# A change to a kernel

A Trainium2 kernel in raw Bass. Each change is traced through the code before it is run; then its result is given, and at the end why.

## The inputs

From the reference program:

~~~python
kernel_name = 'mk_dlrm_tower_d1_rec_r8_e086f3'
~~~

The reference program's inputs, by name, type and shape:

~~~text
dense_ctx: float32 [512, 16]
ids: int32 [512, 39]
tbl_0: float32 [125000, 16]
tbl_1: float32 [12500, 16]
tbl_2: float32 [12500, 16]
tbl_3: float32 [12500, 16]
tbl_4: float32 [1000, 16]
tbl_5: float32 [12500, 16]
tbl_6: float32 [1000, 16]
tbl_7: float32 [12500, 16]
tbl_8: float32 [125000, 16]
tbl_9: float32 [1250, 16]
tbl_10: float32 [1000, 16]
tbl_11: float32 [12500, 16]
tbl_12: float32 [1250, 16]
tbl_13: float32 [1250, 16]
tbl_14: float32 [1250, 16]
tbl_15: float32 [125000, 16]
tbl_16: float32 [1250, 16]
tbl_17: float32 [1250, 16]
tbl_18: float32 [1000, 16]
tbl_19: float32 [1250, 16]
tbl_20: float32 [1000, 16]
tbl_21: float32 [12500, 16]
tbl_22: float32 [12500, 16]
tbl_23: float32 [1250, 16]
tbl_24: float32 [1000, 16]
tbl_25: float32 [1250, 16]
tbl_26: float32 [12500, 16]
tbl_27: float32 [1000, 16]
tbl_28: float32 [1000, 16]
tbl_29: float32 [12500, 16]
tbl_30: float32 [12500, 16]
tbl_31: float32 [1250, 16]
tbl_32: float32 [12500, 16]
tbl_33: float32 [1000, 16]
tbl_34: float32 [12500, 16]
tbl_35: float32 [1000, 16]
tbl_36: float32 [12500, 16]
tbl_37: float32 [125000, 16]
tbl_38: float32 [1250, 16]
W_top1: float32 [400, 512]
b_top1: float32 [512]
W_top2: float32 [512, 256]
b_top2: float32 [256]
W_top3: float32 [256, 1]
L0_rec_f0: float32 [1521, 128]
L0_rec_f1: float32 [4992, 128]
L0_rec_f2: float32 [4992, 128]
~~~

## The kernel

This version passes the check below. Parts that the changes do not touch are left out, as marked.

~~~python
from contextlib import ExitStack
import numpy as np
import concourse.bass as bass
from concourse import mybir
BATCH, FIELDS, DIM, CROSS, CONTEXT = 512, 39, 16, 128, 16
HIDDEN1, HIDDEN2 = 512, 256
P = 128
GROUPS = P // FIELDS
GF = GROUPS * FIELDS
SPT = P // DIM
SPS = SPT * GROUPS
TILES = BATCH // SPT
STEPS = -(-TILES // GROUPS)
LAST_TILES = TILES - (STEPS - 1) * GROUPS
SHIFTS = (FIELDS + 1) // 2
PAIR_CHUNKS = -(-SHIFTS // GROUPS)
AGAIN = PAIR_CHUNKS * GROUPS - 1
FCOLS = FIELDS + 1
YF = 4
Y_CHUNKS = -(-FIELDS // YF)
Y_BANKS = 5
W1_PIECES = 6
W1_COLS = FIELDS * CROSS // W1_PIECES
FIRST_CHUNKS = 3
FIRST_GATHERS = -(-SPT // GROUPS)
FIRST_COLS = FIRST_GATHERS * GROUPS * DIM
FIRST_IDS = GROUPS * FIRST_GATHERS
WARM_UP = 23
SHIFTED = (FIELDS + PAIR_CHUNKS - 1) * GROUPS
S_BUFS = (PAIR_CHUNKS + 1) * GROUPS * P // BATCH
W2_FIELDS = 3
MLP_LOADS = 12
W2_WHOLE = 6
W2_EVERY = (FIELDS - W2_WHOLE) // W2_WHOLE
W2_LOADS = [W2_WHOLE // W2_FIELDS, 6, FIELDS // W2_FIELDS]
INIT_V, INIT_G, MULT_V, ADD_V, ADD_G = range(5)
KIND = [INIT_V, INIT_G, MULT_V, ADD_V, ADD_G, MULT_V, ADD_V, ADD_G, MULT_V, ADD_V]
SLOT = {c: i for i, c in enumerate(c for c in range(Y_CHUNKS) if KIND[c] in (ADD_V, ADD_G))}
def chunk_fields(c):
    return min(YF, FIELDS - c * YF)
PRODUCTS = sum(k != MULT_V for k in KIND)
PRODUCTS_TO = [sum(k != MULT_V for k in KIND[:c + 1]) for c in range(Y_CHUNKS)]
V_STEPS = [chunk_fields(c) if KIND[c] == MULT_V else 1 if KIND[c] == ADD_V else 0
           for c in range(Y_CHUNKS)]
V_OPS_TO = [sum(V_STEPS[:c + 1]) for c in range(Y_CHUNKS)]
V_OPS = V_OPS_TO[-1]
G_OPS_TO = [sum(k == ADD_G for k in KIND[:c + 1]) for c in range(Y_CHUNKS)]
G_OPS = G_OPS_TO[-1]
AT_ROWS = 2
AT_MULTIPLY = [2, 3, 5, 8, 11, 14, 17]
AT_SUM = [7, 10, 13, 16, 19, 22, 25]
AT_R0 = 29
AT_ROWS_FIRST = 16
AT_MULTIPLY_FIRST = [20, 21, 22, 23, 24, 25, 26]
AT_SUM_FIRST = [22, 23, 24, 25, 26, 27, 28]
AT_MULTIPLY_SECOND = [5, 6, 8, 10, 12, 14, 17]
AT_SUM_SECOND = [9, 11, 13, 15, 17, 20, 23]
FIRST_ADDS_AT = {5: 4, 8: 7}
TILE_ROWS_AT = {2: 1, 4: 2}
TILE_SPREAD_AT = {2: 1, 11: 2}
TILE_SPREAD_ON_AT = {3: 1, 12: 2}
TILE_PAIRS_AT = {3: 1, 13: 2}
TILE_PAIRS_ON_AT = {4: 1, 14: 2}
TILE_SUMS_AT = {6: 1, 15: 2}
TILE_SUMS_ON_AT = {7: 1, 17: 2}
def multiplies_at(s):
    if isinstance(s, int) and s < 2:
        return AT_MULTIPLY_SECOND if s else AT_MULTIPLY_FIRST
    return AT_MULTIPLY
def rows_at(s):
    return AT_ROWS_FIRST if isinstance(s, int) and s == 0 else AT_ROWS
def is_first(s):
    return isinstance(s, int) and s == 0
def sums_at(s):
    if isinstance(s, int) and s < 2:
        return AT_SUM_SECOND if s else AT_SUM_FIRST
    return AT_SUM
PAIR_BUFS = 3
GATHERS_BEGUN = 4
GATHERS_AT = [(4, 5), (6,), (7,), (0,), (1, 2), (3,)]
FIRST_GATHERS_AT = [
    [[(1, tuple(range(SPT)))], [], [(2, (0, 1, 2, 3))], [(2, (4, 5))], [(2, (6, 7))], []],
    [[(3, (0, 1))], [(3, (2, 3))], [(3, (4, 5))], [(3, (6, 7))], [(4, (0, 1))], [(4, (2, 3))]],
]
AT_FOLD, AT_X2 = 2, 3
AT_S = 8
R1_LATE = 2
def program(nc, ids, offsets, table, identity, spread, w0_upper, w0_lower, w1, w2, dense, wt1,
            wt1_context, bt1, wt2, bt2, wt3, out):
    f32, f32r, i32 = mybir.dt.float32, mybir.dt.float32r, mybir.dt.int32
    ALU, ACT, AX = mybir.AluOpType, mybir.ActivationFunctionType, mybir.AxisListType
    ctx = ExitStack()
    with ctx:
        def sb(name, shape, dtype):
            return ctx.enter_context(nc.sbuf_tensor(name, shape, dtype))
        def ps(name):
            return ctx.enter_context(nc.psum_tensor(name, [P, 512], f32))
        def sem(name):
            return ctx.enter_context(nc.semaphore(name))
# ... lines 100 to 102 left out
        identity_sb = sb("identity_sb", [GF, GF], f32)
        w0 = sb("w0", [GF, PAIR_CHUNKS * CROSS], f32)
        pairs = sb("pairs", [GF, PAIR_BUFS, GROUPS * P], f32)
        w1_hi = sb("w1_hi", [P, FIELDS * CROSS], f32r)
        with ExitStack() as until_layer_2:
            w1_lo = until_layer_2.enter_context(
                nc.sbuf_tensor("w1_lo", [P, FIELDS * CROSS], f32r))
        with ExitStack() as until_w2_rounded:
            w2_raw = until_w2_rounded.enter_context(
                nc.sbuf_tensor("w2_raw", [P, FIELDS * CROSS], f32))
        w2_lo = sb("w2_lo", [P, FIELDS * CROSS], f32r)
        w2_hi = w1_hi
        w2_whole = sb("w2_whole", [P, W2_WHOLE * CROSS], f32)
        wt1_sb = sb("wt1_sb", [P, 3, HIDDEN1], f32)
        wt1_context_raw = sb("wt1_context_raw", [3 * CONTEXT, HIDDEN1], f32)
        wt1_context_parts = sb("wt1_context_parts", [3 * CONTEXT, HIDDEN1], f32r)
        wt2_sb = sb("wt2_sb", [P, HIDDEN1 // P, HIDDEN2], f32)
        wt3_sb = sb("wt3_sb", [P, HIDDEN2 // P], f32)
        bt1_sb = sb("bt1_sb", [P, HIDDEN1 // P], f32)
        bt2_sb = sb("bt2_sb", [P, HIDDEN2 // P], f32)
# ... lines 123 to 125 left out
        gathered = sb("gathered", [GF, 2, P], f32)
        x0_rows = sb("x0_rows", [P, 2, GROUPS, FCOLS], f32)
        x0_diag = sb("x0_diag", [P, 2, GROUPS, SPT * FCOLS], f32)
        x1_hi = sb("x1_hi", [P, 2, GROUPS * P], f32r)
        x1_lo = sb("x1_lo", [P, 2, GROUPS * P], f32r)
        prod = sb("prod", [P, len(SLOT), YF * CROSS], f32)
        acc_v = sb("acc_v", [P, 2, YF * CROSS], f32)
        acc_g = sb("acc_g", [P, 2, YF * CROSS], f32)
        x2 = sb("x2", [P, 2, CROSS], f32)
        r0 = sb("r0", [P, BATCH], f32)
        r2 = sb("r2", [P, BATCH], f32)
        with ExitStack() as until_rounded:
            S = until_rounded.enter_context(nc.sbuf_tensor("S", [P, FCOLS, BATCH], f32))
        s_lo = sb("s_lo", [P, FCOLS, BATCH], f32r)
        S_flat = S[:, :, :].rearrange("p f b -> p (f b)")
# ... lines 141 to 150 left out
        with ExitStack() as early:
            def sb_early(name, shape, dtype):
                return early.enter_context(nc.sbuf_tensor(name, shape, dtype))
# ... lines 154 to 164 left out
        scratch = [nc.dram_tensor(f"x0_scratch{i}", [FIELDS + AGAIN, GROUPS * P], f32).ap()
# ... lines 166 to 171 left out
        rep_ready = sem("rep_ready")
        w1_loaded = [sem(f"w1_loaded{i}") for i in range(W1_PIECES)]
        mlp_loaded = sem("mlp_loaded")
        w2_loaded = [sem(f"w2_loaded{i}") for i in range(len(W2_LOADS) - 1)]
        rows_known = sem("rows_known")
        rows_taken = sem("rows_taken")
        gather_done = [sem("gather_done0"), sem("gather_done1")]
# ... lines 179 to 188 left out
        g_op = sem("g_op")
        ones_set = sem("ones_set")
        w0_ready = sem("w0_ready")
        w1_hi_ready = sem("w1_hi_ready")
        w1_lo_ready = sem("w1_lo_ready")
        transposed = sem("transposed")
        transposed_first = sem("transposed_first")
        rows_copied = sem("rows_copied")
        pairs_ready = sem("pairs_ready")
        pairs_used = sem("pairs_used")
# ... lines 199 to 203 left out
        v_op = sem("v_op")
        folded = sem("folded")
        x2_ready = sem("x2_ready")
        s_made = sem("s_made")
# ... lines 208 to 217 left out
        def loads_to(s):
            return s * 2 * 16 - 16
        def gathers_to(par, pair):
            return (pair + par) * SPT * 16
        def tile_parts(s):
            return s + GROUPS
        def writes_to(par, pair):
            return (pair + par) * 2 * 16
        def pair_rows(c):
            return GF
        def wait(engine, semaphore, value):
            if not isinstance(value, int) or value > 0:
                engine.wait_ge(semaphore, value)
        def y_bank(c):
            return y_ps[c % Y_BANKS]
        def rep_bank(t):
            return (y_ps[0] if t == 0 else s_ps)[0:GF, 0:P]
        def shifted_place(c):
            if c < FIRST_CHUNKS:
                return s_ps[0:GF, (c + 1) * P:(c + 2) * P]
            return rows_ps[0:GF, (c - FIRST_CHUNKS) * P:(c - FIRST_CHUNKS + 1) * P]
        def wait_chunk_used(engine, c, n):
            if KIND[c] == MULT_V:
                wait(engine, v_op, n * V_OPS + V_OPS_TO[c])
            else:
                wait(engine, prod_ready, n * PRODUCTS + PRODUCTS_TO[c])
        def tiles_of(s):
            return LAST_TILES if isinstance(s, int) and s == STEPS - 1 else GROUPS
        def has(s, ahead):
            return not isinstance(s, int) or s + ahead < STEPS
        def run_steps(engine, step, last_pairs=1):
            step(0, 0, 0)
            step(1, 1, 0)
            with engine.Fori(1, STEPS // 2 - last_pairs) as k:
                step(k * 2, 0, k)
                step(k * 2 + 1, 1, k)
            for s in range(STEPS - 2 * last_pairs, STEPS):
                step(s, s % 2, s // 2)
        block = ctx.enter_context(nc.Block())
        @block.sync
        def _(sp):
# ... lines 259 to 267 left out
                sp.dma_start(w1_raw[:, i * cols:(i + 1) * cols],
                             w1[:, i * cols:(i + 1) * cols]).then_inc(w1_loaded[i], 16)
            def load_later():
                for dst, src in ((wt1_sb[:, :, :], wt1), (wt2_sb[:, :, :], wt2),
                                 (wt3_sb[:, :], wt3), (bt1_sb[:, :], bt1), (bt2_sb[:, :], bt2),
                                 (w2_whole[:, :], w2[:, 0:W2_WHOLE * CROSS])):
                    sp.dma_start(dst, src).then_inc(mlp_loaded, 16)
                for i in range(3):
                    rows = slice(i * CONTEXT, (i + 1) * CONTEXT)
                    sp.dma_start(wt1_context_raw[rows, :], wt1_context).then_inc(mlp_loaded, 16)
                    sp.dma_start(dense_raw[rows, :], dense).then_inc(mlp_loaded, 16)
            def to_scratch_and_back(s, par, pair):
                sp.wait_ge(gather_done[par], gathers_to(par, pair))
# ... lines 281 to 304 left out
            def diag(s, par, pair):
                sp.wait_ge(rows_copied, tile_parts(s))
                sp.sem_inc(sp_waits_over, 1)
                wait(sp, s_made, (s - 1) * GROUPS)
                sp.sem_inc(sp_waits_over, 1)
                for b in range(SPT):
                    rows = slice(b * DIM, (b + 1) * DIM)
                    sp.dma_start(x0_diag[rows, par, :, b * FCOLS:(b + 1) * FCOLS],
                                 x0_rows[rows, par, :, :]).then_inc(diag_loaded[par], 16)
# ... lines 314 to 326 left out
            diag(STEPS - 1, 1, STEPS // 2 - 1)
            sp.wait_ge(y_for_scalar, TILES * PRODUCTS)
            sp.wait_ge(y_for_vector, TILES * (Y_CHUNKS - PRODUCTS))
            for i in range(len(W2_LOADS) - 1):
                cols = slice(W2_LOADS[i] * W2_FIELDS * CROSS, W2_LOADS[i + 1] * W2_FIELDS * CROSS)
                sp.dma_start(w2_raw[:, cols], w2[:, cols]).then_inc(w2_loaded[i], 16)
            sp.wait_ge(y_ready, 1)
            sp.dma_start(out, y_sb[:, :]).then_inc(out_written, 16)
            sp.wait_ge(out_written, 16)
        @block.gpsimd
        def _(gp):
            def take_rows(s, par, pair):
                wait(gp, gather_done[par], gathers_to(par, pair - 1))
                gp.sem_inc(waits_over, 1)
                nc.gpsimd.tensor_copy(
                    rows_now[:, par, :],
                    rows_sb[:, bass.ds(s * SPT + FIRST_IDS - SPT, SPT)]).then_inc(rows_taken, 1)
            def gather(s, par, pair, which):
                gp.wait_ge(rows_taken, s)
                wait(gp, transposed, s - 2)
                wait(gp, scratch_written[par], writes_to(par, pair - 1))
                gp.sem_inc(waits_over, 1)
                for r in which:
                    nc.gpsimd.indirect_dma_start(
                        out=gathered[:, par, r * DIM:(r + 1) * DIM], out_offset=None, in_=table,
                        in_offset=bass.IndirectOffsetOnAxis(ap=rows_now[:, par, r:r + 1], axis=0),
                    ).then_inc(gather_done[par], 16)
            def add(s, par, t, c):
                n, tp = s * GROUPS + t, (par * GROUPS + t) % 2
                width = chunk_fields(c) * CROSS
                gp.wait_ge(prod_ready, n * PRODUCTS + PRODUCTS_TO[c])
                wait(gp, g_op, n * G_OPS + G_OPS_TO[c] - 1)
                nc.gpsimd.tensor_tensor(acc_g[:, tp, 0:width], acc_g[:, tp, 0:width],
                                        prod[:, SLOT[c], 0:width], ALU.add).then_inc(g_op, 1)
            def step(s, par, pair):
                for t in range(tiles_of(s)):
                    for i, c in enumerate(c for c in range(Y_CHUNKS) if KIND[c] == ADD_G):
                        if i < 2:
                            at = t * 2 + i
                            if isinstance(s, int) and s < 2:
                                for of, which in FIRST_GATHERS_AT[s][at]:
                                    if which[0] == 0:
                                        take_rows(of, of % 2, of // 2)
                                    gather(of, of % 2, of // 2, which)
                            elif GATHERS_AT[at][0] >= GATHERS_BEGUN:
                                if has(s, 2):
                                    gather(s + 2, par, pair + 1, GATHERS_AT[at])
                            elif has(s, 3):
                                if GATHERS_AT[at][0] == 0:
                                    take_rows(s + 3, 1 - par, pair + 1 + par)
                                gather(s + 3, 1 - par, pair + 1 + par, GATHERS_AT[at])
                        if not is_first(s) or t > 0:
                            add(s, par, t, c)
            gp.wait_ge(ids_loaded, 32)
            nc.gpsimd.tensor_tensor(rows_sb[:, :], ids_sb[:, :],
                                    offsets_sb[:, :].to_broadcast(
                                        [GF, FIRST_IDS + (STEPS - 1) * SPT]),
                                    ALU.add).then_inc(rows_known, 1)
            gp.wait_ge(rows_known, 1)
            for r in range(FIRST_IDS):
                nc.gpsimd.indirect_dma_start(
# ... lines 388 to 390 left out
                if r == FIRST_GATHERS - 1:
                    gp.sem_inc(first_begun, 1)
            run_steps(gp, step, 2)
            for i in range(W2_LOADS[0], FIELDS // W2_FIELDS):
                cols = slice(i * W2_FIELDS * CROSS, (i + 1) * W2_FIELDS * CROSS)
                gp.wait_ge(w2_hi_ready, i - W2_LOADS[0] + 1)
                nc.gpsimd.tensor_tensor(
                    w2_lo[:, cols], w2_raw[:, cols],
                    w2_hi[:, cols], ALU.subtract).then_inc(w2_lo_ready, 1)
        @block.scalar
        def _(act):
            def copy_rows(s, par, pair):
                tiles = tiles_of(s)
                act.wait_ge(transposed, s)
                wait(act, v_op, (s - 1) * GROUPS * V_OPS)
                wait(act, diag_loaded[par], pair * SPT * 16)
                nc.scalar.activation(
                    x0_rows[:, par, 0:tiles, 0:FIELDS],
                    rows_ps[:, 0:GF].rearrange("p (f t) -> p t f", t=GROUPS)[:, 0:tiles, :],
                    ACT.Copy).then_inc(rows_copied, 1)
            def round_x1(s, par):
                width = tiles_of(s) * P
                act.wait_ge(pairs_used, s * PAIR_CHUNKS)
                nc.scalar.activation(x1_hi[:, par, 0:width], x1_ps[:, 0:width],
                                     ACT.Copy).then_inc(x1_hi_ready, 1)
            def copy_rep(t):
                act.wait_ge(x0_spread, t * 3 + (1 if t == 0 else 2))
                wait(act, first_pairs, t * 2)
                nc.scalar.activation(first_rep, rep_bank(t), ACT.Copy).then_inc(rep_ready, 1)
            def copy_tile_rows(t):
                act.wait_ge(transposed_first, t + 1)
                nc.scalar.activation(x0_rows[:, 0, t, 0:FIELDS],
                                     x1_ps[:, GROUPS * P:GROUPS * P + FIELDS],
                                     ACT.Copy).then_inc(rows_copied, 1)
            def round_tile(t):
                act.wait_ge(first_summed, t + 1)
                cols = slice(t * P, (t + 1) * P)
                nc.scalar.activation(x1_hi[:, 0, cols], x1_ps[:, cols],
                                     ACT.Copy).then_inc(x1_hi_ready, 1)
            def copy_s(s, t):
                n = s * GROUPS + t
                act.wait_ge(s_made, n + 1)
                nc.scalar.activation(
                    S[:, :, bass.ds(s * SPS + t * SPT, SPT)],
                    s_ps[:, 0:SPT * FCOLS].rearrange("p (b f) -> p f b", f=FCOLS),
                    ACT.Copy).then_inc(s_copied, 1)
# ... lines 437 to 455 left out
            def step(s, par, pair):
                if not is_first(s):
                    act.wait_ge(rows_copied, tile_parts(s))
                for t in range(tiles_of(s)):
                    if is_first(s):
                        act.wait_ge(rows_copied, t + 1)
                    for c in range(Y_CHUNKS):
                        at = t * Y_CHUNKS + c
                        if KIND[c] != MULT_V:
                            multiply(s, par, t, c)
                        if is_first(s):
                            if at in TILE_ROWS_AT:
                                copy_tile_rows(TILE_ROWS_AT[at])
                            if at in TILE_SPREAD_AT:
                                copy_rep(TILE_SPREAD_AT[at])
                            if at in TILE_SUMS_ON_AT:
                                round_tile(TILE_SUMS_ON_AT[at])
                        if has(s, 1):
                            if at == rows_at(s):
                                copy_rows(s + 1, 1 - par, pair + par)
                            if at == sums_at(s)[-1]:
                                round_x1(s + 1, 1 - par)
                        if c == AT_S:
                            if t > 0:
                                copy_s(s, t - 1)
                            elif not isinstance(s, int) or s > 0:
                                copy_s(s - 1, GROUPS - 1)
            nc.scalar.dma_start(offsets_sb[:, :], offsets).then_inc(ids_loaded, 16)
            def round_w1(i):
                cols = slice(i * W1_COLS, (i + 1) * W1_COLS)
                act.wait_ge(w1_loaded[i], 16)
                nc.scalar.activation(w1_hi[:, cols], w1_raw[:, cols],
                                     ACT.Copy).then_inc(w1_hi_ready, 1)
            round_w1(0)
            copy_rep(0)
            act.wait_ge(ones_set, 1)
            copy_tile_rows(0)
            round_w1(1)
            round_tile(0)
            for i in range(2, W1_PIECES):
                round_w1(i)
            run_steps(act, step)
            def round_w2(i):
                cols = slice(i * W2_FIELDS * CROSS, (i + 1) * W2_FIELDS * CROSS)
                if i in W2_LOADS:
                    act.wait_ge(w2_loaded[W2_LOADS.index(i)], 16)
                nc.scalar.activation(w2_hi[:, cols], w2_raw[:, cols],
                                     ACT.Copy).then_inc(w2_hi_ready, 1)
            act.wait_ge(mlp_loaded, MLP_LOADS * 16)
            nc.scalar.activation(wt1_context_parts[:, :], wt1_context_raw[:, :],
                                 ACT.Copy).then_inc(context_rounded, 1)
            nc.scalar.activation(dense_parts[:, :], dense_raw[:, :],
                                 ACT.Copy).then_inc(context_rounded, 1)
            copy_s(STEPS - 1, LAST_TILES - 1)
            act.wait_ge(pairs_used, (STEPS - 1) * PAIR_CHUNKS)
            act.wait_ge(s_copied, TILES)
            for f in range(W2_WHOLE, FIELDS):
                i = f - W2_WHOLE
# ... lines 514 to 529 left out
        def _(dve):
            def multiply_pairs(s, par, c):
                width, rows, buf = tiles_of(s) * P, pair_rows(c), c % PAIR_BUFS
                begin = c * GROUPS * P
                shifted = x0_shifted[0:rows, begin:begin + width]
                if isinstance(s, int) and s == 1 and c < FIRST_CHUNKS:
                    dve.wait_ge(x0_first_loaded, 2 * 16)
                else:
                    dve.wait_ge(x0_loaded, loads_to(s))
                if c >= PAIR_BUFS:
                    dve.wait_ge(pairs_used, (s - 1) * PAIR_CHUNKS + c - PAIR_BUFS + 1)
                elif isinstance(s, int) and s == 1:
                    dve.wait_ge(first_summed, GROUPS)
                else:
                    dve.wait_ge(pairs_used, (s - 2) * PAIR_CHUNKS + max(
                        i for i in range(PAIR_CHUNKS) if i % PAIR_BUFS == c) + 1)
                nc.vector.tensor_tensor(pairs[0:rows, buf, 0:width], x0_rep[0:rows, 0:width],
                                        shifted, ALU.mult).then_inc(pairs_ready, 1)
            def expand_tile(t):
                dve.wait_ge(first_done[t], FIRST_GATHERS * 16)
                shape = [GF, FIRST_GATHERS, GROUPS, DIM]
                into = by_tile[:, t * FIRST_COLS:(t + 1) * FIRST_COLS]
                rows = first_gathered[:, t * FIRST_GATHERS * DIM:(t + 1) * FIRST_GATHERS * DIM]
                nc.vector.tensor_tensor(
                    into.rearrange("p (g j d) -> p g j d", g=FIRST_GATHERS, j=GROUPS),
                    rows.rearrange("p (g d) -> p g d", d=DIM).unsqueeze(2).to_broadcast(shape),
                    group_mask.unsqueeze(1).unsqueeze(3).to_broadcast(shape),
                    ALU.mult).then_inc(by_tile_ready, 1)
            def multiply_tile(t, begin, end):
                dve.wait_ge(rep_ready, t + 1)
                dve.wait_ge(x0_spread, t * 3 + (2 if begin == 0 else 3))
                wait(dve, first_summed, t)
                bank = s_ps[0:GF, P:4 * P] if begin == 0 else rows_ps[0:GF, :]
                count = end - begin
                nc.vector.tensor_tensor(
                    pairs_flat[:, begin * P:end * P].rearrange("p (c w) -> p c w", w=P),
                    bank.rearrange("p (c w) -> p c w", w=P),
                    first_rep.unsqueeze(1).to_broadcast([GF, count, P]),
                    ALU.mult).then_inc(first_pairs, 1)
            def rest_of_tile(t):
                cols = slice(t * P, (t + 1) * P)
                dve.wait_ge(x1_hi_ready, t + 1)
                nc.vector.tensor_tensor(x1_lo[:, 0, cols], x1_ps[:, cols], x1_hi[:, 0, cols],
                                        ALU.subtract).then_inc(x1_lo_ready, 1)
            def sum_tile(t):
                nc.vector.tensor_reduce(
                    r0[:, t * SPT:(t + 1) * SPT],
                    x1_ps[:, t * P:(t + 1) * P].rearrange("p (b d) -> p b d", d=DIM),
                    axis=AX.X, op=ALU.add).then_inc(r0_ready, 1)
            def rest_of_x1(s, par):
                width = tiles_of(s) * P
                dve.wait_ge(x1_hi_ready, tile_parts(s))
                nc.vector.tensor_tensor(x1_lo[:, par, 0:width], x1_ps[:, 0:width],
                                        x1_hi[:, par, 0:width], ALU.subtract).then_inc(x1_lo_ready, 1)
            def sum_x1(s, par):
                tiles = tiles_of(s)
                nc.vector.tensor_reduce(
                    r0[:, bass.ds(s * SPS, tiles * SPT)],
                    x1_ps[:, 0:tiles * P].rearrange("p (b d) -> p b d", d=DIM),
                    axis=AX.X, op=ALU.add).then_inc(r0_ready, 1)
            def steps_on(lane, c):
                before = max((i for i in range(c) if V_STEPS[i]), default=None)
                if before is None:
                    return 0
                done = lane + 1 if KIND[before] == MULT_V else 1
                return V_OPS_TO[before] - V_STEPS[before] + done
            def accumulate(s, par, t, c):
                n, tp = s * GROUPS + t, (par * GROUPS + t) % 2
                if KIND[c] == MULT_V:
                    dve.wait_ge(y_for_vector, n * (Y_CHUNKS - PRODUCTS) + c + 1 - PRODUCTS_TO[c])
                    dve.wait_ge(prod_ready, n * PRODUCTS + PRODUCTS_TO[0])
                    for i in range(chunk_fields(c)):
# ... lines 602 to 604 left out
                        nc.vector.scalar_tensor_tensor(
                            lane, y_bank(c)[:, i * CROSS:(i + 1) * CROSS],
                            x0_rows[:, par, t, f:f + 1], lane, ALU.mult, ALU.add).then_inc(v_op, 1)
                else:
                    dve.wait_ge(prod_ready, n * PRODUCTS + PRODUCTS_TO[c])
                    lanes = slice(0, chunk_fields(c) * CROSS)
                    dve.wait_ge(v_op, n * V_OPS + steps_on(chunk_fields(c) - 1, c))
                    nc.vector.tensor_tensor(acc_v[:, tp, lanes], acc_v[:, tp, lanes],
                                            prod[:, SLOT[c], lanes], ALU.add).then_inc(v_op, 1)
            def add_product(c):
                width = chunk_fields(c) * CROSS
                dve.wait_ge(prod_ready, PRODUCTS_TO[c])
                wait(dve, g_op, G_OPS_TO[c] - 1)
                nc.vector.tensor_tensor(acc_g[:, 0, 0:width], acc_g[:, 0, 0:width],
                                        prod[:, SLOT[c], 0:width], ALU.add).then_inc(g_op, 1)
            def merge(n, tp):
                dve.wait_ge(v_op, (n + 1) * V_OPS)
                dve.wait_ge(g_op, (n + 1) * G_OPS)
                nc.vector.tensor_tensor(acc_v[:, tp, :], acc_v[:, tp, :], acc_g[:, tp, :],
                                        ALU.add).then_inc(folded, 1)
            def fold(n, tp):
                dve.wait_ge(folded, n * 2 + 1)
                nc.vector.tensor_tensor(acc_v[:, tp, 0:2 * CROSS], acc_v[:, tp, 0:2 * CROSS],
                                        acc_v[:, tp, 2 * CROSS:4 * CROSS], ALU.add).then_inc(folded, 1)
            def make_x2(n, tp):
                dve.wait_ge(folded, n * 2 + 2)
                wait(dve, s_made, n - 1)
                nc.vector.tensor_tensor(x2[:, tp, :], acc_v[:, tp, 0:CROSS],
                                        acc_v[:, tp, CROSS:2 * CROSS], ALU.add).then_inc(x2_ready, 1)
            def rest_of_w1(i):
                cols = slice(i * W1_COLS, (i + 1) * W1_COLS)
                dve.wait_ge(w1_hi_ready, i + 1)
                nc.vector.tensor_tensor(w1_lo[:, cols], w1_raw[:, cols], w1_hi[:, cols],
                                        ALU.subtract).then_inc(w1_lo_ready, 1)
            def step(s, par, pair):
                if not is_first(s):
                    dve.wait_ge(rows_copied, tile_parts(s))
                for t in range(tiles_of(s)):
                    if is_first(s):
                        dve.wait_ge(rows_copied, t + 1)
                    for c in range(Y_CHUNKS):
                        at = t * Y_CHUNKS + c
                        if KIND[c] in (MULT_V, ADD_V):
                            accumulate(s, par, t, c)
                        if is_first(s):
                            if at in TILE_PAIRS_AT:
                                multiply_tile(TILE_PAIRS_AT[at], 0, FIRST_CHUNKS)
                            if at in TILE_PAIRS_ON_AT:
                                multiply_tile(TILE_PAIRS_ON_AT[at], FIRST_CHUNKS, PAIR_CHUNKS)
                            if at in FIRST_ADDS_AT:
                                add_product(FIRST_ADDS_AT[at])
                            if at in TILE_SUMS_ON_AT:
                                rest_of_tile(TILE_SUMS_ON_AT[at])
                                sum_tile(TILE_SUMS_ON_AT[at])
                        n, before = s * GROUPS + t, (par * GROUPS + t + 1) % 2
                        if c == AT_FOLD and (t or not isinstance(s, int) or s):
                            fold(n - 1, before)
                        if c == AT_X2 and (t or not isinstance(s, int) or s):
                            make_x2(n - 1, before)
                        if has(s, 1):
                            if at in multiplies_at(s):
                                multiply_pairs(s + 1, 1 - par, multiplies_at(s).index(at))
                            if at == sums_at(s)[-1]:
                                rest_of_x1(s + 1, 1 - par)
                            if at == AT_R0:
                                sum_x1(s + 1, 1 - par)
                    merge(n, (par * GROUPS + t) % 2)
            nc.vector.memset(x0_rows[:, :, :, FIELDS:FCOLS], 1.0).then_inc(ones_set, 1)
            nc.vector.memset(x0_diag[:, :, :, :], 0.0).then_inc(diag_cleared, 1)
            dve.wait_ge(w0_loaded, 32)
            nc.vector.tensor_tensor(w0[:, :], w0_raw[0], w0_raw[1], ALU.add).then_inc(w0_ready, 1)
            dve.wait_ge(spread_loaded, 16)
            expand_tile(0)
# ... lines 678 to 714 left out
        def _(pe):
            mm = nc.tensor.matmul
            def transpose_rows(s, par, pair):
                pe.wait_ge(gather_done[par], gathers_to(par, pair))
                if isinstance(s, int) and s == 1:
                    pe.wait_ge(first_pairs, GROUPS * 2)
                else:
                    pe.wait_ge(rows_copied, tile_parts(s - 1))
                nc.tensor.transpose(rows_ps[:, 0:GF], gathered[:, par, :],
                                    identity_sb[:, :]).then_inc(transposed, 1)
            def sum_pairs(s, par, c):
                width, rows, i = tiles_of(s) * P, pair_rows(c), (s - 1) * PAIR_CHUNKS + c
                if c == 0:
                    pe.wait_ge(r0_ready, tile_parts(s - 1))
                out, buf = x1_ps[:, 0:width], c % PAIR_BUFS
                w = slice(c * CROSS, (c + 1) * CROSS)
                first, final = c == 0, c == PAIR_CHUNKS - 1
                pe.wait_ge(pairs_ready, i + 1)
                mm(out, w0[0:rows, w], pairs[0:rows, buf, 0:width], start=first,
                   stop=final).then_inc(pairs_used, 1)
            def y_chunk(s, par, t, c):
                n, width = s * GROUPS + t, chunk_fields(c) * CROSS
                if c >= Y_BANKS:
                    wait_chunk_used(pe, c - Y_BANKS, n)
                elif not isinstance(n, int) or n > 0:
                    wait_chunk_used(pe, c + Y_CHUNKS - Y_BANKS, n - 1)
                if isinstance(s, int) and s == 0 and t == 0:
                    pe.wait_ge(w1_lo_ready, -(-(c * YF * CROSS + width) // W1_COLS))
                y = y_bank(c)[:, 0:width]
                w = slice(c * YF * CROSS, c * YF * CROSS + width)
                hi, lo = x1_hi[:, par, t * P:(t + 1) * P], x1_lo[:, par, t * P:(t + 1) * P]
                mm(y, hi, w1_hi[:, w], start=True, stop=False)
                mm(y, hi, w1_lo[:, w], start=False, stop=False)
                mm(y, lo, w1_hi[:, w], start=False, stop=True).then_inc(
                    y_for_vector if KIND[c] == MULT_V else y_for_scalar, 1)
            def make_s(s, par, pair, t):
                n, tp = s * GROUPS + t, (par * GROUPS + t) % 2
                pe.wait_ge(x2_ready, n + 1)
                pe.wait_ge(diag_loaded[par], (pair + 1) * SPT * 16)
                wait(pe, s_copied, n)
                if isinstance(n, int) and n == 0:
                    pe.wait_ge(first_pairs, GROUPS * 2 - 1)
                mm(s_ps[:, 0:SPT * FCOLS], x2[:, tp, :], x0_diag[:, par, t, :],
                   start=True, stop=True).then_inc(s_made, 1)
            def step(s, par, pair):
                if not is_first(s):
                    pe.wait_ge(x1_hi_ready, tile_parts(s))
                    pe.wait_ge(x1_lo_ready, tile_parts(s))
                for t in range(tiles_of(s)):
                    if is_first(s):
                        pe.wait_ge(x1_hi_ready, t + 1)
                        pe.wait_ge(x1_lo_ready, t + 1)
                    for c in range(Y_CHUNKS):
                        at = t * Y_CHUNKS + c
                        y_chunk(s, par, t, c)
                        if is_first(s):
                            if at in TILE_ROWS_AT:
                                tile_rows(TILE_ROWS_AT[at])
                            if at in TILE_SPREAD_AT:
                                repeat_tile(TILE_SPREAD_AT[at])
                                shift_tile(TILE_SPREAD_AT[at], 0, FIRST_CHUNKS)
                            if at in TILE_SPREAD_ON_AT:
                                shift_tile(TILE_SPREAD_ON_AT[at], FIRST_CHUNKS, PAIR_CHUNKS)
                            if at in TILE_SUMS_AT:
                                sum_tile_pairs(TILE_SUMS_AT[at], 0, FIRST_CHUNKS)
                            if at in TILE_SUMS_ON_AT:
                                sum_tile_pairs(TILE_SUMS_ON_AT[at], FIRST_CHUNKS, PAIR_CHUNKS)
                        if has(s, 1):
                            if at == rows_at(s):
                                transpose_rows(s + 1, 1 - par, pair + par)
                            if at in sums_at(s):
                                sum_pairs(s + 1, 1 - par, sums_at(s).index(at))
                        if c == AT_S:
                            if t > 0:
                                make_s(s, par, pair, t - 1)
                            elif not isinstance(s, int) or s > 0:
                                make_s(s - 1, 1 - par, pair - 1 + par, GROUPS - 1)
            def tile_cols(t):
                return by_tile[:, t * FIRST_COLS:t * FIRST_COLS + P]
            def tile_rows(t):
                pe.wait_ge(by_tile_ready, t + 1)
                wait(pe, rows_copied, t)
                if t > 0:
                    pe.wait_ge(r0_ready, 1)
                mm(x1_ps[:, GROUPS * P:GROUPS * P + FIELDS], tile_cols(t),
                   repeated_to[:, 0:GF:GROUPS], start=True, stop=True).then_inc(transposed_first, 1)
            def repeat_tile(t):
                if t > 0:
                    pe.wait_ge(first_pairs, t * 2 - 1)
                mm(rep_bank(t), repeated_to, tile_cols(t), start=True,
                   stop=True).then_inc(x0_spread, 1)
            def shift_tile(t, begin, end):
                wait(pe, first_pairs, t * 2 - 1 if begin == 0 else t * 2)
                for c in range(begin, end):
                    last = mm(shifted_place(c), shifted_to[:, c * GROUPS:c * GROUPS + GF],
                              tile_cols(t), start=True, stop=True)
                last.then_inc(x0_spread, 1)
# ... lines 812 to 837 left out
            def units_of(m):
                return slice(m * P, (m + 1) * P)
            def hidden_from_r0(m):
                mm(h_ps[m][:, :], wt1_sb[:, 0, units_of(m)], r0[:, :], start=True, stop=False)
            def hidden_from_r1(m):
                mm(h_ps[m][:, :], wt1_sb[:, 1, units_of(m)], S[:, FIELDS, :], start=False, stop=False)
# ... lines 844 to 860 left out
            for f in range(W2_WHOLE, FIELDS):
# ... lines 862 to 866 left out
                last = mm(r2_ps[:, :], w2_hi[:, w], s_lo[:, f, :],
                          start=False, stop=f == FIELDS - 1)
                last.then_inc(r2_made if f == FIELDS - 1 else s_used, 1)
                if i % W2_EVERY == W2_EVERY - 1:
                    whole = i // W2_EVERY
# ... lines 872 to 876 left out
            for m in range(HIDDEN1 // P):
                mm(h_ps[m][:, :], wt1_sb[:, 2, m * P:(m + 1) * P], r2[:, :],
                   start=False, stop=True).then_inc(h1_made, 1)
            for k in range(HIDDEN1 // P):
                pe.wait_ge(h1_ready[k % 2], k // 2 + 1)
                for m in range(HIDDEN2 // P):
                    last = mm(h2_ps[m][:, :], wt2_sb[:, k, m * P:(m + 1) * P], h1[:, k, :],
# ... lines 884 to 890 left out
            last.then_inc(y_made, 1)
def pair_layout(w0):
    w0 = w0.reshape(FIELDS, FIELDS, CROSS)
    upper = np.zeros((FIELDS, GROUPS, PAIR_CHUNKS, CROSS), np.float32)
    lower = np.zeros((FIELDS, GROUPS, PAIR_CHUNKS, CROSS), np.float32)
    f = np.arange(FIELDS)
    for s in range(SHIFTS):
        j, c = s // PAIR_CHUNKS, s % PAIR_CHUNKS
        upper[:, j, c] = w0[f, (f + s) % FIELDS]
        if s:
            lower[:, j, c] = w0[(f + s) % FIELDS, f]
    return upper.reshape(GF, -1), lower.reshape(GF, -1)
def kernel(**inputs):
# ... lines 904 to 911 left out
    first = np.minimum(np.arange(FIRST_GATHERS)[:, None] * GROUPS + np.arange(GROUPS), SPT - 1)
    first = ids[:SPS].reshape(GROUPS, SPT, FIELDS)[:, first]
    first = first.transpose(3, 2, 0, 1).reshape(GF, FIRST_IDS)
# ... lines 915 to 919 left out
    at = np.arange(SHIFTED)
# ... lines 921 to 923 left out
    def by_g(w):
        return w.reshape(FIELDS, CROSS, CROSS).transpose(1, 0, 2)
    wt1 = x["W_top1"]
# ... lines 927 to 946 left out
    args = [nc.dram_tensor(k, v.shape, mybir.dt.from_np(v.dtype), kind="ExternalInput").ap()
            for k, v in arrays.items()]
    out = nc.dram_tensor("out_y", (1, BATCH), mybir.dt.float32, kind="ExternalOutput").ap()
# ... lines 950 to 953 left out
~~~

## The check

Each version is built for the chip and then run in the instruction-level simulator with its race detector on. The run must end, and the outputs must be finite and agree with the reference within bounds. A version can fail by a data race, a semaphore race, a deadlock, NaN or inf, wrong values, a read of memory that it has not written, or a refusal by the build. The simulator fills memory that was never written with NaN and refuses most reads of bytes that still belong to an earlier tile. The race detector takes semaphore waits and drains, with what follows from them, as order. Queue order serves between TensorE's matmuls and transposes, except in the row-tile case below; on another engine it does not order a compute instruction's write after an earlier compute instruction's read, whatever the distance. It also counts as data races, when nothing orders them, two engines on one PSUM bank and 32-partition quadrant, reads included; two matmuls from different row tiles of one tiling mode into one bank and quadrant; and two Pool instructions in which different Q7 cores both read or both write the same 16 partitions, the cores being counted from each operand's start partition. A wait on an engine's compute instruction covers its earlier compute instructions. Most reads of SBUF or PSUM bytes last written under another tensor's name are refused, padding included.

## Change 1, to the kernel above

~~~diff
--- before.py
+++ after.py
@@ -29,7 +29,7 @@
 SHIFTED = (FIELDS + PAIR_CHUNKS - 1) * GROUPS
 S_BUFS = (PAIR_CHUNKS + 1) * GROUPS * P // BATCH
 W2_FIELDS = 3
-MLP_LOADS = 12
+MLP_LOADS = 11
 W2_WHOLE = 6
 W2_EVERY = (FIELDS - W2_WHOLE) // W2_WHOLE
 W2_LOADS = [W2_WHOLE // W2_FIELDS, 6, FIELDS // W2_FIELDS]
@@ -82,7 +82,10 @@
     [[(1, tuple(range(SPT)))], [], [(2, (0, 1, 2, 3))], [(2, (4, 5))], [(2, (6, 7))], []],
     [[(3, (0, 1))], [(3, (2, 3))], [(3, (4, 5))], [(3, (6, 7))], [(4, (0, 1))], [(4, (2, 3))]],
 ]
-AT_FOLD, AT_X2 = 2, 3
+AT_FOLD, AT_X2 = 4, 5
+SPLIT = [2, 5]
+AT_HIGH = [6, 15]
+AT_REST = [7, 16]
 AT_S = 8
 R1_LATE = 2
 def program(nc, ids, offsets, table, identity, spread, w0_upper, w0_lower, w1, w2, dense, wt1,
@@ -103,6 +106,10 @@
         identity_sb = sb("identity_sb", [GF, GF], f32)
         w0 = sb("w0", [GF, PAIR_CHUNKS * CROSS], f32)
         pairs = sb("pairs", [GF, PAIR_BUFS, GROUPS * P], f32)
+        w0_hi = sb("w0_hi", [GF, len(SPLIT), CROSS], f32r)
+        w0_lo = sb("w0_lo", [GF, len(SPLIT), CROSS], f32r)
+        pairs_hi = sb("pairs_hi", [GF, GROUPS * P], f32r)
+        pairs_lo = sb("pairs_lo", [GF, GROUPS * P], f32r)
         w1_hi = sb("w1_hi", [P, FIELDS * CROSS], f32r)
         with ExitStack() as until_layer_2:
             w1_lo = until_layer_2.enter_context(
@@ -114,9 +121,7 @@
         w2_hi = w1_hi
         w2_whole = sb("w2_whole", [P, W2_WHOLE * CROSS], f32)
         wt1_sb = sb("wt1_sb", [P, 3, HIDDEN1], f32)
-        wt1_context_raw = sb("wt1_context_raw", [3 * CONTEXT, HIDDEN1], f32)
         wt1_context_parts = sb("wt1_context_parts", [3 * CONTEXT, HIDDEN1], f32r)
-        wt2_sb = sb("wt2_sb", [P, HIDDEN1 // P, HIDDEN2], f32)
         wt3_sb = sb("wt3_sb", [P, HIDDEN2 // P], f32)
         bt1_sb = sb("bt1_sb", [P, HIDDEN1 // P], f32)
         bt2_sb = sb("bt2_sb", [P, HIDDEN2 // P], f32)
@@ -126,6 +131,8 @@
         gathered = sb("gathered", [GF, 2, P], f32)
         x0_rows = sb("x0_rows", [P, 2, GROUPS, FCOLS], f32)
         x0_diag = sb("x0_diag", [P, 2, GROUPS, SPT * FCOLS], f32)
+        wt2_sb = x0_diag[:, :, :, :].rearrange("p i t w -> p (i t w)")[
+            :, 0:HIDDEN1 // P * HIDDEN2].rearrange("p (k m) -> p k m", m=HIDDEN2)
         x1_hi = sb("x1_hi", [P, 2, GROUPS * P], f32r)
         x1_lo = sb("x1_lo", [P, 2, GROUPS * P], f32r)
         prod = sb("prod", [P, len(SLOT), YF * CROSS], f32)
@@ -134,6 +141,7 @@
         x2 = sb("x2", [P, 2, CROSS], f32)
         r0 = sb("r0", [P, BATCH], f32)
         r2 = sb("r2", [P, BATCH], f32)
+        wt1_context_raw = r2[0:3 * CONTEXT, :]
         with ExitStack() as until_rounded:
             S = until_rounded.enter_context(nc.sbuf_tensor("S", [P, FCOLS, BATCH], f32))
         s_lo = sb("s_lo", [P, FCOLS, BATCH], f32r)
@@ -172,6 +180,7 @@
         rep_ready = sem("rep_ready")
         w1_loaded = [sem(f"w1_loaded{i}") for i in range(W1_PIECES)]
         mlp_loaded = sem("mlp_loaded")
+        wt2_loaded = sem("wt2_loaded")
         w2_loaded = [sem(f"w2_loaded{i}") for i in range(len(W2_LOADS) - 1)]
         rows_known = sem("rows_known")
         rows_taken = sem("rows_taken")
@@ -189,6 +198,8 @@
         g_op = sem("g_op")
         ones_set = sem("ones_set")
         w0_ready = sem("w0_ready")
+        w0_hi_ready, w0_lo_ready = sem("w0_hi_ready"), sem("w0_lo_ready")
+        pairs_hi_ready, pairs_lo_ready = sem("pairs_hi_ready"), sem("pairs_lo_ready")
         w1_hi_ready = sem("w1_hi_ready")
         w1_lo_ready = sem("w1_lo_ready")
         transposed = sem("transposed")
@@ -225,6 +236,10 @@
             return (pair + par) * 2 * 16
         def pair_rows(c):
             return GF
+        def splits_to(s, k):
+            return (s - 2) * len(SPLIT) + k + 1
+        def is_split(s):
+            return not isinstance(s, int) or s > 1
         def wait(engine, semaphore, value):
             if not isinstance(value, int) or value > 0:
                 engine.wait_ge(semaphore, value)
@@ -268,8 +283,7 @@
                 sp.dma_start(w1_raw[:, i * cols:(i + 1) * cols],
                              w1[:, i * cols:(i + 1) * cols]).then_inc(w1_loaded[i], 16)
             def load_later():
-                for dst, src in ((wt1_sb[:, :, :], wt1), (wt2_sb[:, :, :], wt2),
-                                 (wt3_sb[:, :], wt3), (bt1_sb[:, :], bt1), (bt2_sb[:, :], bt2),
+                for dst, src in ((wt1_sb[:, :, :], wt1), (wt3_sb[:, :], wt3), (bt1_sb[:, :], bt1), (bt2_sb[:, :], bt2),
                                  (w2_whole[:, :], w2[:, 0:W2_WHOLE * CROSS])):
                     sp.dma_start(dst, src).then_inc(mlp_loaded, 16)
                 for i in range(3):
@@ -330,6 +344,8 @@
             for i in range(len(W2_LOADS) - 1):
                 cols = slice(W2_LOADS[i] * W2_FIELDS * CROSS, W2_LOADS[i + 1] * W2_FIELDS * CROSS)
                 sp.dma_start(w2_raw[:, cols], w2[:, cols]).then_inc(w2_loaded[i], 16)
+            sp.wait_ge(s_made, TILES)
+            sp.dma_start(wt2_sb, wt2).then_inc(wt2_loaded, 16)
             sp.wait_ge(y_ready, 1)
             sp.dma_start(out, y_sb[:, :]).then_inc(out_written, 16)
             sp.wait_ge(out_written, 16)
@@ -358,8 +374,17 @@
                 wait(gp, g_op, n * G_OPS + G_OPS_TO[c] - 1)
                 nc.gpsimd.tensor_tensor(acc_g[:, tp, 0:width], acc_g[:, tp, 0:width],
                                         prod[:, SLOT[c], 0:width], ALU.add).then_inc(g_op, 1)
+            def merge(n, tp):
+                wait(gp, v_op, (n + 1) * V_OPS)
+                wait(gp, g_op, (n + 1) * G_OPS)
+                nc.gpsimd.tensor_tensor(acc_v[:, tp, :], acc_v[:, tp, :], acc_g[:, tp, :],
+                                        ALU.add).then_inc(folded, 1)
             def step(s, par, pair):
                 for t in range(tiles_of(s)):
+                    n, before = s * GROUPS + t, (par * GROUPS + t + 1) % 2
+                    begun = isinstance(s, int) and s < 2
+                    if begun and (t or s):
+                        merge(n - 1, before)
                     for i, c in enumerate(c for c in range(Y_CHUNKS) if KIND[c] == ADD_G):
                         if i < 2:
                             at = t * 2 + i
@@ -375,6 +400,8 @@
                                 if GATHERS_AT[at][0] == 0:
                                     take_rows(s + 3, 1 - par, pair + 1 + par)
                                 gather(s + 3, 1 - par, pair + 1 + par, GATHERS_AT[at])
+                        if i == 0 and not begun:
+                            merge(n - 1, before)
                         if not is_first(s) or t > 0:
                             add(s, par, t, c)
             gp.wait_ge(ids_loaded, 32)
@@ -391,6 +418,7 @@
                 if r == FIRST_GATHERS - 1:
                     gp.sem_inc(first_begun, 1)
             run_steps(gp, step, 2)
+            merge(TILES - 1, (TILES - 1) % 2)
             for i in range(W2_LOADS[0], FIELDS // W2_FIELDS):
                 cols = slice(i * W2_FIELDS * CROSS, (i + 1) * W2_FIELDS * CROSS)
                 gp.wait_ge(w2_hi_ready, i - W2_LOADS[0] + 1)
@@ -413,6 +441,13 @@
                 act.wait_ge(pairs_used, s * PAIR_CHUNKS)
                 nc.scalar.activation(x1_hi[:, par, 0:width], x1_ps[:, 0:width],
                                      ACT.Copy).then_inc(x1_hi_ready, 1)
+            def round_pairs(s, k):
+                c, width = SPLIT[k], tiles_of(s) * P
+                act.wait_ge(pairs_ready, (s - 1) * PAIR_CHUNKS + c + 1)
+                before = SPLIT[k - 1] + 1 if k else SPLIT[-1] + 1 - PAIR_CHUNKS
+                act.wait_ge(pairs_used, (s - 1) * PAIR_CHUNKS + before)
+                nc.scalar.activation(pairs_hi[:, 0:width], pairs[:, c % PAIR_BUFS, 0:width],
+                                     ACT.Copy).then_inc(pairs_hi_ready, 1)
             def copy_rep(t):
                 act.wait_ge(x0_spread, t * 3 + (1 if t == 0 else 2))
                 wait(act, first_pairs, t * 2)
@@ -473,6 +508,8 @@
                         if has(s, 1):
                             if at == rows_at(s):
                                 copy_rows(s + 1, 1 - par, pair + par)
+                            if at in AT_HIGH and is_split(s + 1):
+                                round_pairs(s + 1, AT_HIGH.index(at))
                             if at == sums_at(s)[-1]:
                                 round_x1(s + 1, 1 - par)
                         if c == AT_S:
@@ -494,6 +531,9 @@
             round_tile(0)
             for i in range(2, W1_PIECES):
                 round_w1(i)
+            nc.scalar.activation(
+                w0_hi[:, :, :], w0[:, :].rearrange("p (c h) -> p c h", h=CROSS)[:, 2:6:3, :],
+                ACT.Copy).then_inc(w0_hi_ready, 1)
             run_steps(act, step)
             def round_w2(i):
                 cols = slice(i * W2_FIELDS * CROSS, (i + 1) * W2_FIELDS * CROSS)
@@ -545,6 +585,17 @@
                         i for i in range(PAIR_CHUNKS) if i % PAIR_BUFS == c) + 1)
                 nc.vector.tensor_tensor(pairs[0:rows, buf, 0:width], x0_rep[0:rows, 0:width],
                                         shifted, ALU.mult).then_inc(pairs_ready, 1)
+            def rest_of_pairs(s, k):
+                c, width = SPLIT[k], tiles_of(s) * P
+                dve.wait_ge(pairs_hi_ready, splits_to(s, k))
+                nc.vector.tensor_tensor(pairs_lo[:, 0:width], pairs[:, c % PAIR_BUFS, 0:width],
+                                        pairs_hi[:, 0:width],
+                                        ALU.subtract).then_inc(pairs_lo_ready, 1)
+            def rest_of_w0():
+                dve.wait_ge(w0_hi_ready, 1)
+                nc.vector.tensor_tensor(
+                    w0_lo[:, :, :], w0[:, :].rearrange("p (c h) -> p c h", h=CROSS)[:, 2:6:3, :],
+                    w0_hi[:, :, :], ALU.subtract).then_inc(w0_lo_ready, 1)
             def expand_tile(t):
                 dve.wait_ge(first_done[t], FIRST_GATHERS * 16)
                 shape = [GF, FIRST_GATHERS, GROUPS, DIM]
@@ -617,11 +668,6 @@
                 wait(dve, g_op, G_OPS_TO[c] - 1)
                 nc.vector.tensor_tensor(acc_g[:, 0, 0:width], acc_g[:, 0, 0:width],
                                         prod[:, SLOT[c], 0:width], ALU.add).then_inc(g_op, 1)
-            def merge(n, tp):
-                dve.wait_ge(v_op, (n + 1) * V_OPS)
-                dve.wait_ge(g_op, (n + 1) * G_OPS)
-                nc.vector.tensor_tensor(acc_v[:, tp, :], acc_v[:, tp, :], acc_g[:, tp, :],
-                                        ALU.add).then_inc(folded, 1)
             def fold(n, tp):
                 dve.wait_ge(folded, n * 2 + 1)
                 nc.vector.tensor_tensor(acc_v[:, tp, 0:2 * CROSS], acc_v[:, tp, 0:2 * CROSS],
@@ -661,14 +707,17 @@
                             fold(n - 1, before)
                         if c == AT_X2 and (t or not isinstance(s, int) or s):
                             make_x2(n - 1, before)
+                        if is_first(s) and at == AT_R0:
+                            rest_of_w0()
                         if has(s, 1):
+                            if at in AT_REST and is_split(s + 1):
+                                rest_of_pairs(s + 1, AT_REST.index(at))
                             if at in multiplies_at(s):
                                 multiply_pairs(s + 1, 1 - par, multiplies_at(s).index(at))
                             if at == sums_at(s)[-1]:
                                 rest_of_x1(s + 1, 1 - par)
                             if at == AT_R0:
                                 sum_x1(s + 1, 1 - par)
-                    merge(n, (par * GROUPS + t) % 2)
             nc.vector.memset(x0_rows[:, :, :, FIELDS:FCOLS], 1.0).then_inc(ones_set, 1)
             nc.vector.memset(x0_diag[:, :, :, :], 0.0).then_inc(diag_cleared, 1)
             dve.wait_ge(w0_loaded, 32)
@@ -729,9 +778,19 @@
                 out, buf = x1_ps[:, 0:width], c % PAIR_BUFS
                 w = slice(c * CROSS, (c + 1) * CROSS)
                 first, final = c == 0, c == PAIR_CHUNKS - 1
-                pe.wait_ge(pairs_ready, i + 1)
-                mm(out, w0[0:rows, w], pairs[0:rows, buf, 0:width], start=first,
-                   stop=final).then_inc(pairs_used, 1)
+                if c in SPLIT and is_split(s):
+                    k = SPLIT.index(c)
+                    pe.wait_ge(pairs_lo_ready, splits_to(s, k))
+                    if isinstance(s, int) and s == 2:
+                        pe.wait_ge(w0_lo_ready, 1)
+                    hi, lo = pairs_hi[0:rows, 0:width], pairs_lo[0:rows, 0:width]
+                    mm(out, w0_hi[0:rows, k, :], hi, start=first, stop=False)
+                    mm(out, w0_lo[0:rows, k, :], hi, start=False, stop=False)
+                    mm(out, w0_hi[0:rows, k, :], lo, start=False, stop=final).then_inc(pairs_used, 1)
+                else:
+                    pe.wait_ge(pairs_ready, i + 1)
+                    mm(out, w0[0:rows, w], pairs[0:rows, buf, 0:width], start=first,
+                       stop=final).then_inc(pairs_used, 1)
             def y_chunk(s, par, t, c):
                 n, width = s * GROUPS + t, chunk_fields(c) * CROSS
                 if c >= Y_BANKS:
@@ -877,6 +936,7 @@
             for m in range(HIDDEN1 // P):
                 mm(h_ps[m][:, :], wt1_sb[:, 2, m * P:(m + 1) * P], r2[:, :],
                    start=False, stop=True).then_inc(h1_made, 1)
+            pe.wait_ge(wt2_loaded, 16)
             for k in range(HIDDEN1 // P):
                 pe.wait_ge(h1_ready[k % 2], k // 2 + 1)
                 for m in range(HIDDEN2 // P):
~~~

### Trace

1. Hunks in order:
- `MLP_LOADS` 12 to 11.
- `AT_FOLD, AT_X2` to 4, 5. New `SPLIT = [2, 5]`, `AT_HIGH = [6, 15]`, `AT_REST = [7, 16]`.
- New f32r tensors `w0_hi`, `w0_lo`, `pairs_hi`, `pairs_lo`.
- `wt1_context_raw` becomes a view of `r2`, and `wt2_sb` a view of `x0_diag`.
- New semaphores `wt2_loaded`, `w0_hi_ready`, `w0_lo_ready`, `pairs_hi_ready`, `pairs_lo_ready`; helpers `splits_to`, `is_split`.
- SP: the `wt2` load moves behind `s_made >= TILES`.
- `merge` moves from Vector to GpSimd.
- Scalar: `round_pairs` and the rounding of `w0`.
- Vector: `rest_of_pairs`, `rest_of_w0`.
- TensorE: three f32r matmuls for chunks 2 and 5, and a wait on `wt2_loaded`.

2. Constants. GROUPS = 3, GF = 117, SPT = 8, TILES = 64, STEPS = 22, LAST_TILES = 1, SHIFTS = 20, PAIR_CHUNKS = 7, Y_CHUNKS = 10. V_OPS = 3 times 4 plus 3 = 15, and G_OPS = 2. In a full step `at` runs from 0 to 29.

3. `MLP_LOADS`. `load_later` now issues five loads from the tuple (`wt1`, `wt3`, `bt1`, `bt2`, `w2_whole`) and 3 times 2 in the loop, which makes 11. The wait of 11 * 16 is exact.

4. Space. The additions are 2 * 2 * 128 * 4 = 2048 bytes and 2 * 384 * 4 = 3072 bytes per partition, 5120 in all. The removals are 512 * 4 = 2048 and 4 * 256 * 4 = 4096, 6144 in all. The sum shrinks by 1024 bytes.

5. `wt2_sb` in `x0_diag`. The row is 2 * 3 * 8 * 40 = 1920 elements and the view takes 1024. The tensor name is the same. Does the load overwrite a live diagonal? Its readers are the matmuls of `make_s`, each of which increments `s_made`, and SP has `sp.wait_ge(s_made, TILES)` with TILES = 64. The diagonal DMAs landed before those matmuls through `diag_loaded`. The new reader has `pe.wait_ge(wt2_loaded, 16)`. Closed.

6. `wt1_context_raw` in `r2`. The view is 48 partitions by 512, and HIDDEN1 = 512. Scalar reads it after `mlp_loaded`, ahead of its later `w2_hi` roundings. The matmuls that fill `r2_ps` use that `w2_hi`, so the evacuation into `r2` should follow them; the lines holding its waits are left out.

7. `merge` on GpSimd. Operands are `acc_v` and `acc_g`, both SBUF, which the engine can reach; the Trainium skill's GPSIMD page bars only PSUM. First trip, s = 0, t = 1: `merge(0, 0)`, where `before` = (0 + 1 + 1) % 2 = 0, waits `v_op >= 15` and `g_op >= 2`. In tile 0 the `g_op` increments come from `add_product` on Vector at positions 5 and 8. No cycle there: `fold(0)` sits in tile 1 at c = 4, while tile 0's work needs no merge.
Can `merge(1)` increment `folded` before `fold(0)` does? It waits `v_op >= 30`, which includes Vector's operation at c = 9 of tile 1, behind `fold(0)` in that queue. The wait covers earlier instructions, so the counts stay ordered. A middle trip `merge(n - 1, before)` at i == 0 has the same shape, and the final `merge(TILES - 1, 1)` follows `run_steps`.

8. `w0_hi`. The slice `[:, 2:6:3, :]` of seven chunks picks 2 and 5, which matches `SPLIT`. Does Scalar read `w0` after it is written? `copy_tile_rows(0)` waits `transposed_first >= 1`. That matmul waits `by_tile_ready >= 1`, incremented by `expand_tile(0)`, which follows the `w0` addition on Vector. Closed by that chain. `rest_of_w0` runs at s = 0, at = 29, before step 1, where TensorE first waits `w0_lo_ready`.

9. Reuse of `pairs_hi`. For k = 1, `before` = 3, so chunk 2 has been used. For k = 0, `before` = 6 - 7 = -1, which at s = 2 gives `pairs_used >= 6`: chunk 5 of the previous step. `pairs_lo` is rewritten only behind `pairs_hi_ready`. No stale overwrite.

10. Positions in a middle step. With `AT_MULTIPLY = [2, 3, 5, 8, 11, 14, 17]`, chunk 2 is multiplied at 5, rounded at 6, and its rest taken at 7. Chunk 5 goes 14, 15, 16. TensorE sums them at 13 and 22. These positions agree.

11. Step 0. `is_split(1)` is false, so no split occurs there. Vector runs `multiply_pairs(1, ...)` seven times, at 20 to 26, and `pairs_ready` reaches 7.

12. Step 1. `is_split(s + 1)` is `is_split(2)`, and 2 > 1 makes it true. Is the table of positions the same here? `multiplies_at(1)` returns `AT_MULTIPLY_SECOND = [5, 6, 8, 10, 12, 14, 17]`, which the diff leaves alone. Chunks 0 and 1 are multiplied at 5 and 6, and chunk 2 at 8. `AT_REST[0]` is 7.

13. Vector's queue in step 1, by `at`:
- at 5: `multiply_pairs(2, 0, 0)`, `pairs_ready` = 8.
- at 6: chunk 1, `pairs_ready` = 9.
- at 7: `rest_of_pairs(2, 0)`, with `dve.wait_ge(pairs_hi_ready, splits_to(s, k))`, where `splits_to` = 0 * 2 + 0 + 1 = 1.
- at 8: chunk 2, which would make `pairs_ready` = 10.

14. Who raises `pairs_hi_ready` to 1? Only `round_pairs`, first called on Scalar at s = 1, at = 6 as `round_pairs(2, 0)`. It has `act.wait_ge(pairs_ready, (s - 1) * PAIR_CHUNKS + c + 1)` = 7 + 2 + 1 = 10. The tenth increment is Vector's multiply at 8, behind the blocked wait at 7. Could another writer supply it? `multiply_tile` increments `first_pairs`, not `pairs_ready`. TensorE's own `pe.wait_ge(pairs_ready, i + 1)` with i = (s - 1) * 7 + c confirms the count begins at s = 1. The cycle is closed: Vector waits for Scalar, and Scalar for a later Vector instruction.

15. Does anything break the cycle on another schedule? Both queues issue in program order, and both waits are unconditional in the unrolled `step(1, 1, 0)`. The second split in that step (chunk 5 at 14, 15, 16) would be well ordered but is never reached.

16. Weighing. Aliases, counts, the moved merge and the new buffers hold in the printed lines. The one certain fault is in the second step, where the rest of chunk 2 is placed at 7 and its product is made at 8. On every schedule Vector and Scalar should stop there, and TensorE, GpSimd and SP behind them. The forecast is a deadlock.

Verdict before the run: it deadlocks (chance of passing: 2 in 100).

### Result

The version deadlocked.

~~~text
DeadlockException: Deadlock detected!
simulate(): machine quiescent with 18 timeline(s) still parked — deadlock:
  Core 0: ACT waits for DVE, DVE waits for ACT.
  The program has branches, so an instruction said to be still to come may never run.
  Core 0: ACT is stuck at I-1133 (EventSemaphore, just before kernel.py:449): pairs_ready (Sem148) is 9 and must be >= 10. DVE I-2334 (TensorTensor, kernel.py:586) would add 1, but comes 7 instructions after I-2321, where DVE is stuck; 25 more instructions would add to it.
  Core 0: DVE is stuck at I-2321 (TensorTensor, kernel.py:591): pairs_hi_ready (Sem141) is 0 and must be >= 1. ACT I-1134 (Activation, kernel.py:449) would add 1, but comes 1 instruction after I-1133, where AC
~~~

## Trying a fix

Steps 13 and 14 found it: ACT at I-1133 needs `pairs_ready` 10 and has 9, while DVE at I-2321 needs `pairs_hi_ready` 1 and has 0. `AT_HIGH[0]` and `AT_REST[0]` must suit both multiply tables: 8 and 9 follow either product and precede the sum at 13.

~~~diff
--- before.py
+++ after.py
@@ -85,6 +85,6 @@
 AT_FOLD, AT_X2 = 4, 5
 SPLIT = [2, 5]
-AT_HIGH = [6, 15]
-AT_REST = [7, 16]
+AT_HIGH = [8, 15]
+AT_REST = [9, 16]
 AT_S = 8
 R1_LATE = 2
~~~

Vector now issues chunk 2's product at 8 in step 1 and at 5 later, always before the rest at 9; TensorE sums it at 13 in both tables. Chunk 5 keeps 14, 15, 16. No count or space changes. The remaining risk is a fault the deadlock hid: the moved `merge` against left-out waits on the accumulators, or the views of `r2` and `x0_diag`. The printed chains hold, so a pass is more likely. Chance of passing: 80 in 100.

The patched version passed the check.

The run confirms that positions 8 and 9 end the deadlock, and no second fault showed; the patched version was not run on a chip. The patch cures the fault and keeps every split. "8 and 9 follow either product" is loose for 8: in step 1 Scalar's rounding shares position 8 with the product and is ordered by `pairs_ready`. Later steps give up two positions of slack before 13; tables for step 1 alone would keep 6 and 7 there.

## Why change 1 failed

The deciding rule, from the code and the message, is that an increment queued behind a wait cannot be one that the wait needs, directly or, as here, through another engine's wait. The Trainium skill's PSUM page calls the Scalar and Vector queues strict FIFO, so a chip would hang too (not run). In the printed lines before the change only TensorE waited for `pairs_ready`, and Vector waited for no rounding of a product, so the later products of step 1 closed no cycle.

The trace in hindsight. The forecast before the first run was right, by the real cause. Steps 12 to 14 decided it. Step 6 rested on left-out lines for the write into `r2`. The patched version keeps the aliases, the moved `merge` and the reuse of `pairs_hi`, so its pass supports steps 5 to 9 in the simulator.

To carry over. When work is inserted at fixed positions between a producer and a consumer, check those positions against every schedule table the steps can select, including the tables of the first steps. Here the positions of chunk 2's split fitted `AT_MULTIPLY` but not `AT_MULTIPLY_SECOND`.
